# A change to a kernel

A Trainium2 kernel in raw Bass. Each change is traced through the code before it is run; then its result is given, and at the end why.

## The inputs

The reference program's inputs, by name, type and shape:

~~~text
L0_attn_hidden_states: float32 [8, 512, 128]
L0_attn_Wq: float32 [128, 128]
L0_attn_Wk: float32 [128, 128]
L0_attn_Wv: float32 [128, 128]
L0_attn_Wg: float32 [128, 128]
L0_attn_Wo: float32 [128, 128]
L0_attn_lepe_w: float32 [128, 1, 5]
L0_attn_lepe_b: float32 [128]
L0_ffn_shared_gate: float32 [256, 128]
L0_ffn_shared_up: float32 [256, 128]
L0_ffn_shared_down: float32 [128, 256]
L0_ffn_gate_w: float32 [8, 128, 256]
L0_ffn_up_w: float32 [8, 128, 256]
L0_ffn_down_w: float32 [8, 256, 128]
L0_ffn_router_w: float32 [8, 128]
L0_ffn_routing_bias: float32 [8]
~~~

## The kernel

This version passes the check below. Parts that the changes do not touch are left out, as marked.

~~~python
from contextlib import ExitStack
import numpy as np
import concourse.bass as bass
from concourse import mybir
P = 128
ALU = mybir.AluOpType
ACT = mybir.ActivationFunctionType
AX = mybir.AxisListType
F32 = mybir.dt.float32
F32R = mybir.dt.float32r
I32 = mybir.dt.int32
B, S, D = 8, 512, 128
T = S // P
NH, DK = 8, 16
E = 8
NE = E + 1
I = 256
HALVES = I // P
STEPS = NE * HALVES
ROUTED = E * HALVES
TAPS = 5
PAD = TAPS // 2
HR = 6
WD = 4
VW = D + 2
LAG = 4
# ... lines 27 to 31 left out
def build(nc, x, wq, wqp, wk, wv, wg, wo, lepe_w, lepe_b, sgate, sup, sdown, gate_w, up_w, down_w,
          router, rbias, cos_f, sin_f, cos_t, sin_t, blockmask, headmask, expand, tri, ident_in, out):
    with ExitStack() as ctx:
        def sb(name, shape, dt=F32):
            return ctx.enter_context(nc.sbuf_tensor(name, shape, dt))
        def ps(name):
            return ctx.enter_context(nc.psum_tensor(name, [P, 512], F32))
        def sem(name):
            return ctx.enter_context(nc.semaphore(name))
        gate_ps = [ps(f"gate_ps{i}") for i in range(2)]
        up_ps = [ps(f"up_ps{i}") for i in range(3)]
# ... lines 43 to 49 stand in the diff
        raw_attn = sb("raw_attn", [P, NA * D + E])
        aw_hi = sb("aw_hi", [P, NA * D + E], F32R)
        aw_lo = sb("aw_lo", [P, NA * D + E], F32R)
        Q, QP, K, V, G = [slice(i * D, (i + 1) * D) for i in range(NA)]
        R = slice(NA * D, NA * D + E)
        wo_sb = sb("wo_sb", [P, D])
        taps = sb("taps", [P, TAPS])
        tap_bias = sb("tap_bias", [P, 1])
        rbias_sb = sb("rbias_sb", [P, E])
        cosf = sb("cosf", [P, S])
        sinf = sb("sinf", [P, S])
        cost = sb("cost", [P, T, DK])
        sint = sb("sint", [P, T, DK])
        bmask = sb("bmask", [P, D])
        hmask = sb("hmask", [P, NH])
        expd = sb("expd", [T * NH, T, D])
        tri_sb = sb("tri_sb", [P, E, E])
        ident = sb("ident", [P, P])
        x_ln = sb("x_ln", [P, T, D])
        x_res = sb("x_res", [P, T, D])
        x1 = sb("x1", [P, T, D])
        x2 = sb("x2", [P, T, D])
        x3 = sb("x3", [P, T, D])
        xn = {l: sb(f"xn{l}", [P, T, D]) for l in (1, 2, 3)}
        xt_hi = {l: sb(f"xt_hi{l}", [P, S], F32R) for l in (1, 2, 3)}
        xt_lo = {l: sb(f"xt_lo{l}", [P, S], F32R) for l in (1, 2, 3)}
# ... lines 76 to 91 left out
        wT = {l: sb(f"wT{l}", [T * E, P]) for l in (1, 3)}
        w_bc = {l: sb(f"w_bc{l}", [P, E, S]) for l in (1, 3)}
        g = sb("g", [P, 3, S])
        gw = sb("gw", [P, 3, S])
        h = sb("h", [P, 2, S])
        h_hi = sb("h_hi", [P, HR, S], F32R)
        h_lo = sb("h_lo", [P, HR, S], F32R)
        yT = sb("yT", [P, S])
# ... lines 100 to 107 stand in the diff
        vsum = sb("vsum", [P, 1])
        ogate = sb("ogate", [P, S])
        kv_bd = sb("kv_bd", [P, D])
        ks_bd = sb("ks_bd", [P, NH])
        den = sb("den", [P, T * NH])
        rden = sb("rden", [P, T * NH])
# ... lines 114 to 125 stand in the diff
        pads_set = sem("pads_set")
        gate_ready, up_ready, silu_done, gw_done = sem("gate_ready"), sem("up_ready"), sem("silu_done"), sem("gw_done")
        h_done, hi_done, lo_done, down_done = sem("h_done"), sem("hi_done"), sem("lo_done"), sem("down_done")
        acc_copied = sem("acc_copied")
        ln_link = {l: sem(f"ln_link{l}") for l in (1, 2, 3)}
        xn_done = {l: sem(f"xn_done{l}") for l in (1, 2, 3)}
        xnT_ready = {l: sem(f"xnT_ready{l}") for l in (1, 2, 3)}
        xt_hi_done = {l: sem(f"xt_hi_done{l}") for l in (1, 2, 3)}
        xt_lo_done = {l: sem(f"xt_lo_done{l}") for l in (1, 2, 3)}
        logits_ready = {l: sem(f"logits_ready{l}") for l in (1, 3)}
        clamped = {l: sem(f"clamped{l}") for l in (1, 3)}
        sig_done = {l: sem(f"sig_done{l}") for l in (1, 3)}
        route_link = {l: sem(f"route_link{l}") for l in (1, 3)}
        wtok_done = {l: sem(f"wtok_done{l}") for l in (1, 3)}
        wT_ready = {l: sem(f"wT_ready{l}") for l in (1, 3)}
        wT_copied = {l: sem(f"wT_copied{l}") for l in (1, 3)}
        w_stored = {l: sem(f"w_stored{l}") for l in (1, 3)}
        w_bc_loaded = {l: [sem(f"w_bc_loaded{l}_{i}") for i in range(WD)] for l in (1, 3)}
        y_tok_ready = {l: sem(f"y_tok_ready{l}") for l in (1, 3)}
        x1_done, x2_done, x3_done, x3_free = sem("x1_done"), sem("x2_done"), sem("x3_done"), sem("x3_free")
        q_ready, qp_ready, k_ready, vT_ready, v_ready, og_ready = (sem(n) for n in (
            "q_ready", "qp_ready", "k_ready", "vT_ready", "v_ready", "og_ready"))
        q_cos_done, q_sin_done, q_rot_done = sem("q_cos_done"), sem("q_sin_done"), sem("q_rot_done")
        k_copied, k_link, k_rot_done = sem("k_copied"), sem("k_link"), sem("k_rot_done")
        tap_done = sem("tap_done")
        vT_done, v_tok_done, og_done = sem("vT_done"), sem("v_tok_done"), sem("og_done")
        kv_ready, kv_bd_done, den_ready, den_link = sem("kv_ready"), sem("kv_bd_done"), sem("den_ready"), sem("den_link")
        rden_done, rdenT_ready, rdenT_done, rbc_ready, rbc_done = (sem(n) for n in (
            "rden_done", "rdenT_ready", "rdenT_done", "rbc_ready", "rbc_done"))
        conv0_done, conv_link, num_ready, att_done = sem("conv0_done"), sem("conv_link"), sem("num_ready"), sem("att_done")
        o_sum_done, oT_done, proj_ready = sem("o_sum_done"), sem("oT_done"), sem("proj_ready")
        def wait(eng, s, value):
            if not isinstance(value, int) or value > 0:
                eng.wait_ge(s, value)
        def F1(c):
            return 1, c, (0 if isinstance(c, int) and c == 0 else 2 * c - 1)
        def F2(c):
# ... lines 163 to 180 stand in the diff
                wait(sp, xn_done[1], c)
                sp.dma_start(x_ln[:], x[c].rearrange("(t p) d -> p t d", p=P)).then_inc(x_ln_loaded, 16)
# ... lines 183 to 246 stand in the diff
        def _(pe):
            def product3(dst, w_h, w_l, m_h, m_l, start, stop):
                pe.matmul(dst, w_h, m_h, start=start, stop=False)
                pe.matmul(dst, w_l, m_h, start=False, stop=False)
# ... lines 251 to 256 stand in the diff
                if isinstance(p[2], int) and p[2] == 0 and half == 0:
# ... lines 258 to 268 stand in the diff
                pe.wait_ge(lo_done, n)
                if k == 0:
                    wait(pe, acc_copied, p[2])
                at = slice(2 * I + half * D, 2 * I + half * D + D)
                product3(down_ps[:], w_hi[:, e, at], w_lo[:, e, at], h_hi[:, k % HR, :], h_lo[:, k % HR, :],
                         k == 0, k == STEPS - 1).then_inc(down_done, 1)
            def turn(l, src, ready, value, bank, free, done):
                def piece():
# ... lines 277 to 279 left out
                    for t in range(T):
                        mm = pe.transpose(bank[:, t * P:(t + 1) * P], src(t), ident[:])
                    mm.then_inc(done, 1)
                return piece
            def xn_turn(l, c, bank, *free):
                return turn(l, lambda t: xn[l][:, t, :], xn_done[l], c + 1, bank, free, xnT_ready[l])
            def y_turn(l, p, bank, *free):
                return turn(l, lambda t: yT[:, t * P:(t + 1) * P], acc_copied, p[2] + 1, bank, free,
                            y_tok_ready[l])
            def logits(l, c, bank, *free):
                def piece():
                    pe.wait_ge(xt_lo_done[l], c + 1)
                    for s, v in free:
# ... lines 293 to 299 stand in the diff
            def w_turn(l, c, bank, *free):
                def piece():
                    pe.wait_ge(wtok_done[l], c + 1)
                    for s, v in free:
                        wait(pe, s, v)
                    pe.transpose(bank[0:T * E, 0:P], wtok[l][:].rearrange("p e t -> p (e t)"),
                                 ident[:]).then_inc(wT_ready[l], 1)
                return piece
            def project(c, w, bank, done, *free):
                def piece():
                    pe.wait_ge(xt_lo_done[2], c + 1)
                    for s, v in free:
                        wait(pe, s, v)
                    product3(bank[:], aw_hi[:, w], aw_lo[:, w], xt_hi[2][:], xt_lo[2][:],
                             True, True).then_inc(done, 1)
# ... lines 315 to 348 left out
                def piece():
                    pe.wait_ge(rden_done, c + 1)
                    for s, v in free:
                        wait(pe, s, v)
                    pe.transpose(bank[0:T * NH, 0:P], rden[:], ident[:]).then_inc(rdenT_ready, 1)
# ... lines 354 to 364 left out
                def piece():
                    pe.wait_ge(kv_bd_done, c + 1)
                    pe.wait_ge(q_rot_done, c + 1)
                    for s, v in free:
                        wait(pe, s, v)
                    pe.matmul(bank[:], kv_bd[:], q_rot[:], start=True, stop=True).then_inc(num_ready, 1)
# ... lines 371 to 386 left out
            def attn1(c, prev1, prev0, *before_xn2):
# ... lines 388 to 395 left out
            def attn2(c, *before_den):
                return (kv(c, m0, (v_tok_done, c + 1)),
                        denominators(c, m1, (og_done, c + 1), *before_den),
                        rden_turn(c, m0, (kv_bd_done, c + 1)),
# ... lines 400 to 442 stand in the diff
                n = count(p, k)
                act.wait_ge(gate_ready, n)
                wait(act, h_done, n - 3)
                nc.scalar.activation(g[:, k % 3, :], gate_ps[k % 2][:], ACT.Silu).then_inc(silu_done, 1)
            def round_h(p, k):
                n = count(p, k)
                act.wait_ge(h_done, n)
                wait(act, down_done, n - HR)
                nc.scalar.activation(h_hi[:, k % HR, :], h[:, k % 2, :], ACT.Copy).then_inc(hi_done, 1)
            def copy(dst, src, ready, value, done, *free):
                def piece():
                    act.wait_ge(ready, value)
                    for s, v in free:
                        wait(act, s, v)
                    nc.scalar.activation(dst, src, ACT.Copy).then_inc(done, 1)
                return piece
# ... lines 459 to 465 stand in the diff
                    nc.scalar.activation(rt[l][:, 0], lneg[l][:], ACT.Silu)
                    nc.scalar.activation(rt[l][:, 1], lpos[l][:], ACT.Tanh, scale=0.5).then_inc(sig_done[l], 1)
                return piece
            def copy_wT(l, c, bank):
                return copy(wT[l][:], bank[0:T * E, 0:P], wT_ready[l], c + 1, wT_copied[l],
                            (w_stored[l], 16 * c))
            def values_T(c):
                def piece():
                    act.wait_ge(vT_ready, c + 1)
                    wait(act, conv_link, 4 * c)
                    wait(act, att_done, c)
                    nc.scalar.activation(vT[:, PAD:PAD + S], misc[1][:], ACT.Copy,
                                         accum_out=vsum[:]).then_inc(vT_done, 1)
# ... lines 479 to 482 left out
            def first_tap(c):
                def piece():
                    act.wait_ge(vT_done, c + 1)
                    wait(act, o_sum_done, c)
                    nc.scalar.activation(conv, vT[:, 0:S], ACT.Identity, bias=tap_bias[:, 0:1],
                                         scale=taps[:, 0:1]).then_inc(conv0_done, 1)
                return piece
            def tap(c, j):
                def piece():
                    if j > 1:
                        act.wait_ge(conv_link, 4 * c + j - 1)
# ... lines 494 to 510 stand in the diff
                      15: (tap(i, 1),), 16: (tap(i, 2),), 17: (tap(i, 3),)}
                if n is not None:
# ... lines 513 to 543 stand in the diff
            def weigh(p, k):
                l, c, before = p
                n, e = count(p, k), k // HALVES - 1
                if e < 0:
                    return
                if k % HALVES == 0 and e % (E // WD) == 0:
# ... lines 550 to 556 stand in the diff
                    pool.wait_ge(q_sin_done, c + 1)
                    wait(pool, num_ready, c)
                    nc.gpsimd.tensor_tensor(q_rot[:], qc[:], qs[:], ALU.add).then_inc(q_rot_done, 1)
                return piece
# ... lines 561 to 573 stand in the diff
                    nc.gpsimd.tensor_tensor(heads(ks_, half, DK), heads(k_tok, 0, half), table(sint, half, DK),
# ... lines 575 to 581 stand in the diff
                    if j == 1:
                        pool.wait_ge(conv0_done, c + 1)
                    pool.wait_ge(tap_done, 4 * c + j)
                    if j > 1:
# ... lines 586 to 608 stand in the diff
            def chain(s, base):
                made = []
                def link(issue):
                    n = len(made)
                    def piece():
                        if n:
                            dve.wait_ge(s, base + n)
                        issue().then_inc(s, 1)
# ... lines 617 to 620 left out
            def hidden(p, k):
# ... lines 622 to 632 left out
            def cut_h(p, k):
                n = count(p, k)
                dve.wait_ge(hi_done, n)
                v.tensor_tensor(h_lo[:, k % HR, :], h[:, k % 2, :], h_hi[:, k % HR, :].bitcast(F32),
                                ALU.subtract).then_inc(lo_done, 1)
            def ln(l, c, src, ready, value):
# ... lines 639 to 658 left out
                newton = ()
# ... lines 660 to 665 left out
                def normalize():
                    dve.wait_ge(ln_link[l], (c + 1) * LN_LINKS)
                    wait(dve, xnT_ready[l], c)
                    for t in range(T):
                        ins = v.tensor_scalar(xn[l][:, t, :], src[:, t, :], mv[:, t, 0:1], rstd[:, t:t + 1],
                                              ALU.subtract, ALU.mult)
                    ins.then_inc(xn_done[l], 1)
                return moments, root + newton, (normalize,)
# ... lines 674 to 680 stand in the diff
                link = chain(route_link[l], c * ROUTE_LINKS)
                L, neg, pos, pt = lg[l], lneg[l], lpos[l], rt[l]
                mine = pr[l][:].rearrange("p t (e o) -> p t e o", o=1).to_broadcast([P, T, E, E])
# ... lines 684 to 690 left out
                def clamp():
                    dve.wait_ge(route_link[l], c * ROUTE_LINKS + 1)
                    v.tensor_scalar(neg[:], L[:], -1.0, None, ALU.min)
                    v.tensor_scalar(pos[:], L[:], -1.0, None, ALU.max).then_inc(clamped[l], 1)
# ... lines 695 to 738 left out
                def piece():
                    dve.wait_ge(ready, c + 1)
                    wait(dve, q_rot_done, c)
                    v.tensor_tensor(dst[:], bank[:], table[:], ALU.mult).then_inc(done, 1)
                return piece
            def mask_kv(c, bank):
                def piece():
                    dve.wait_ge(kv_ready, c + 1)
                    wait(dve, num_ready, c)
                    v.tensor_tensor(kv_bd[:], bank[:, 0:D], bmask[:], ALU.mult)
                    v.tensor_scalar(ks_bd[:], hmask[:], bank[:, D:D + 1], None, ALU.mult).then_inc(kv_bd_done, 1)
# ... lines 750 to 758 left out
            def attend(c, bank):
                def piece():
                    dve.wait_ge(num_ready, c + 1)
                    dve.wait_ge(rbc_done, c + 1)
                    dve.wait_ge(vT_done, c + 1)
                    wait(dve, oT_done, c)
                    v.scalar_tensor_tensor(out=att, in0=bank[:], scalar=vsum[:, 0:1], in1=rden_bc[:],
                                           op0=ALU.add, op1=ALU.mult).then_inc(att_done, 1)
                return piece
            def apply_gate(c):
                def piece():
                    dve.wait_ge(att_done, c + 1)
                    dve.wait_ge(conv_link, 4 * c + 4)
                    v.tensor_tensor(att, att, conv, ALU.add).then_inc(o_sum_done, 1)
                    dve.wait_ge(o_sum_done, c + 1)
                    dve.wait_ge(og_done, c + 1)
# ... lines 775 to 798 stand in the diff
                      9: (cut_xn(2, i, misc[1]),),
                      12: (q_part(i, misc[0], cosf, qc, q_ready, q_cos_done),),
                      12.5: (q_part(i, misc[1], sinf, qs, qp_ready, q_sin_done),),
                      16.5: (mask_kv(i, misc[0]),)}
                if n is not None:
                    (m, newton, norm), r = ln(1, n, x_ln, x_ln_loaded, 16 * n + 16), route(1, n, misc[0])
                    at[0.5], at[1], at[1.5] = m, newton[0:2], newton[2:5]
                    at[2], at[2.5], at[3], at[3.5] = newton[5:7], newton[7:9], newton[9:], norm
# ... lines 807 to 855 stand in the diff
    inv = (f(1.0) / f(10000.0) ** (np.arange(0, DK, 2, dtype=f) / f(DK))).astype(f)
    freq = np.arange(S, dtype=f)[:, None] * inv[None, :]
# ... lines 858 to 862 left out
    expand = np.zeros((T * NH, T, D), f)
# ... lines 864 to 866 left out
    return {
        "cos_f": np.ascontiguousarray(np.tile(cos, (1, NH)).T), "sin_f": np.ascontiguousarray(np.tile(sin, (1, NH)).T),
# ... lines 869 to 899 left out
~~~

## The check

Each version is built for the chip and then run in the instruction-level simulator with its race detector on. The run must end, and the outputs must be finite and agree with the reference within bounds. A version can fail by a data race, a semaphore race, a deadlock, NaN or inf, wrong values, a read of memory that it has not written, or a refusal by the build. The simulator fills memory that was never written with NaN and refuses most reads of bytes that still belong to an earlier tile.

## Change 1, to the kernel above

~~~diff
--- before.py
+++ after.py
@@ -43,7 +43,7 @@
         down_ps = ps("down_ps")
         misc = [ps(f"misc{i}") for i in range(2)]
         EW = 3 * I
-        raw = sb("raw_weights", [P, 3, EW])
+        raw = sb("raw_weights", [P, E // 2, EW])
         w_hi = sb("w_hi", [P, NE, EW], F32R)
         w_lo = sb("w_lo", [P, NE, EW], F32R)
         NA = 5
@@ -100,8 +100,6 @@
         qc = sb("qc", [P, S])
         qs = sb("qs", [P, S])
         q_rot = sb("q_rot", [P, S])
-        k_tok = sb("k_tok", [P, T, D])
-        ks_ = sb("ks", [P, T, D])
         k_rot = sb("k_rot", [P, T, D])
         v_tok = sb("v_tok", [P, T, VW])
         vT = sb("vT", [P, S + 2 * PAD])
@@ -114,12 +112,17 @@
         rdenT = sb("rdenT", [T * NH, P])
         rden_bc = sb("rden_bc", [P, S])
         spare = raw[:].rearrange("p r n -> p (r n)")
-        conv = spare[:, 0:S]
-        tapped = spare[:, S:2 * S]
-        att = spare[:, 2 * S:3 * S]
-        oT = spare[:, 3 * S:4 * S]
+        conv, tapped, att, oT, k_tok, ks_ = [spare[:, n * S:(n + 1) * S] for n in range(6)]
+        k_tok, ks_ = [ap.rearrange("p (t d) -> p t d", t=T) for ap in (k_tok, ks_)]
+        early = w_bc[1][:].rearrange("p e n -> p (e n)")[:, 0:(1 + E // 2) * EW].rearrange("p (r n) -> p r n", n=EW)
+        def uncut(e, n=1):
+            if e == 0:
+                return early[:, E // 2:]
+            e -= 1
+            return early[:, e:e + n] if e < E // 2 else raw[:, e - E // 2:e - E // 2 + n]
         w_dram = {l: nc.dram_tensor(f"w_scratch{l}", [B, T * E, P], F32).ap() for l in (1, 3)}
-        w_loaded = [sem(f"w_loaded{i}") for i in range(3)]
+        w_loaded = [sem(f"w_loaded{i}") for i in range(1 + E // 2)]
+        router_loaded, router_hi_done, router_lo_done = sem("router_loaded"), sem("router_hi_done"), sem("router_lo_done")
         attn_loaded, const_loaded, ident_loaded = sem("attn_loaded"), sem("const_loaded"), sem("ident_loaded")
         x_ln_loaded, x_res_loaded = sem("x_ln_loaded"), sem("x_res_loaded")
         w_hi_done, w_lo_done, attn_hi_done, attn_lo_done = sem("w_hi_done"), sem("w_lo_done"), sem("attn_hi_done"), sem("attn_lo_done")
@@ -163,18 +166,47 @@
             return 3, c, (2 * B - 1 if isinstance(c, int) and c == B - 1 else 2 * c + 2)
         def count(p, k):
             return p[2] * STEPS + k + 1
-        def run_phase(pieces, cur, prev, front, back, back_lag):
+        def side(l, c):
+            if isinstance(c, int) and (l, c) in ((1, 0), (3, B - 1)):
+                return 4 - l
+            return l
+        def every(p):
+            return [(p, k) for k in range(STEPS)]
+        def spaced(p, first, slots):
+            work = [None] * STEPS
+            for n, slot in enumerate(slots):
+                work[slot] = (p, first + n)
+            return work
+        def last(p, end=STEPS):
+            return [(p, k) for k in range(end - LAG, end)]
+        WIDE = ((0, 1, 2, 3, 5, 7, 9, 11, 13, 15, 17), (2, 4, 7, 9, 11, 14, 16))
+        FIRST = len(WIDE[0])
+        assert FIRST + len(WIDE[1]) == STEPS
+        def run_phase(pieces, work, before, front, back, back_lag):
+            steps = before + [step for step in work if step]
+            n = len(before)
             for k in range(STEPS):
-                if cur:
-                    front(cur, k)
-                j = k - back_lag
-                if back and j >= 0 and cur:
-                    back(cur, j)
-                if back and j < 0 and prev:
-                    back(prev, STEPS + j)
+                if work[k]:
+                    front(*work[k])
+                    if back and n >= back_lag:
+                        back(*steps[n - back_lag])
+                    n += 1
                 for piece in pieces.get(k, ()):
                     piece()
         block = ctx.enter_context(nc.Block())
+        aw_raw = raw_attn[:, 0:NA * D]
+        router_raw = raw_attn[:, R]
+        def spread_weights(eng, l, c, p_before):
+            wait(eng, wT_copied[l], c + 1)
+            eng.dma_start(w_dram[l][c], wT[l][:]).then_inc(w_stored[l], 16)
+            wait(eng, w_stored[l], 16 * c + 16)
+            if p_before is not None:
+                wait(eng, gw_done, p_before[2] * ROUTED + ROUTED)
+            rows = T * E // WD
+            for i in range(WD):
+                eng.dma_start(w_bc[side(l, c)][:, i * E // WD:(i + 1) * E // WD].rearrange("p e n -> p (e n)"),
+                              w_dram[l][c, i * rows:(i + 1) * rows].rearrange("(o r) n -> o (r n)", o=1)
+                              .to_broadcast([P, rows * P])).then_inc(w_bc_loaded[l][i], 16)
         @block.sync
         def _(sp):
             def load_x_ln(c):
@@ -183,64 +215,56 @@
             def load_x_res(c):
                 wait(sp, x1_done, c)
                 sp.dma_start(x_res[:], x[c].rearrange("(t p) d -> p t d", p=P)).then_inc(x_res_loaded, 16)
-            def spread_weights(l, c, p_before):
-                wait(sp, wT_copied[l], c + 1)
-                sp.dma_start(w_dram[l][c], wT[l][:]).then_inc(w_stored[l], 16)
-                wait(sp, w_stored[l], 16 * c + 16)
-                if p_before is not None:
-                    wait(sp, gw_done, p_before[2] * ROUTED + ROUTED)
-                rows = T * E // WD
-                for i in range(WD):
-                    sp.dma_start(w_bc[l][:, i * E // WD:(i + 1) * E // WD].rearrange("p e n -> p (e n)"),
-                                 w_dram[l][c, i * rows:(i + 1) * rows].rearrange("(o r) n -> o (r n)", o=1)
-                                 .to_broadcast([P, rows * P])).then_inc(w_bc_loaded[l][i], 16)
             def store(c):
                 wait(sp, x3_done, c + 1)
                 sp.dma_start(out[c].rearrange("(t p) d -> p t d", p=P), x3[:]).then_inc(x3_free, 16)
             sp.sem_inc(x3_free, 16)
             load_x_ln(0)
+            sp.dma_start(router_raw, router).then_inc(router_loaded, 16)
             sp.dma_start(ident[:], ident_in).then_inc(ident_loaded, 16)
-            for o, w in enumerate((wq, wqp, wk, wv, wg)):
-                sp.dma_start(raw_attn[:, o * D:(o + 1) * D], w).then_inc(attn_loaded, 16)
-            sp.dma_start(raw_attn[:, R], router).then_inc(attn_loaded, 16)
+            def load_weights(n, experts, gs, us, ds):
+                dst = uncut(experts.start, experts.stop - experts.start)
+                sp.dma_start(dst[:, :, 0:I], gs).then_inc(w_loaded[n], 16)
+                sp.dma_start(dst[:, :, I:2 * I], us).then_inc(w_loaded[n], 16)
+                for j in range(experts.stop - experts.start):
+                    sp.dma_start(dst[:, j, 2 * I:].rearrange("p (s d) -> p s d", s=HALVES),
+                                 ds[j].rearrange("(s p) d -> p s d", p=P)).then_inc(w_loaded[n], 16)
+            load_weights(0, slice(0, 1), sgate.rearrange("p (e n) -> p e n", e=1),
+                         sup.rearrange("p (e n) -> p e n", e=1), (sdown,))
             sp.dma_start(rbias_sb[:], rbias.rearrange("(o e) -> o e", o=1).to_broadcast([P, E])).then_inc(ident_loaded, 16)
             sp.dma_start(tri_sb[:].rearrange("p e j -> p (e j)"), tri.to_broadcast([P, E * E])).then_inc(ident_loaded, 16)
-            for e in range(NE):
-                wait(sp, w_lo_done, e - 2)
-                r = raw[:, e % 3]
-                gs, us, ds = (sgate, sup, sdown) if e == 0 else (gate_w[e - 1], up_w[e - 1], down_w[e - 1])
-                sp.dma_start(r[:, 0:I], gs).then_inc(w_loaded[e % 3], 16)
-                sp.dma_start(r[:, I:2 * I], us).then_inc(w_loaded[e % 3], 16)
-                sp.dma_start(r[:, 2 * I:].rearrange("p (s d) -> p s d", s=HALVES),
-                             ds.rearrange("(s p) d -> p s d", p=P)).then_inc(w_loaded[e % 3], 16)
-                if e == 1:
-                    for dst, src in ((wo_sb[:], wo), (taps[:], lepe_w.rearrange("d o k -> d (o k)")),
-                                     (tap_bias[:], lepe_b.rearrange("(d o) -> d o", o=1)),
-                                     (cosf[:], cos_f), (sinf[:], sin_f),
-                                     (cost[:], cos_t.rearrange("(t p) d -> p t d", p=P)),
-                                     (sint[:], sin_t.rearrange("(t p) d -> p t d", p=P)),
-                                     (bmask[:], blockmask), (hmask[:], headmask), (expd[:], expand)):
-                        sp.dma_start(dst, src).then_inc(const_loaded, 16)
-                if e == 2:
-                    spread_weights(1, 0, None)
+            for n in range(E // 2):
+                pair = slice(2 * n, 2 * n + 2)
+                load_weights(n + 1, slice(2 * n + 1, 2 * n + 3), gate_w[pair].rearrange("e p n -> p e n"),
+                             up_w[pair].rearrange("e p n -> p e n"), (down_w[2 * n], down_w[2 * n + 1]))
+            load_x_ln(1)
+            for o, w in enumerate((wq, wqp, wk, wv, wg)):
+                sp.dma_start(aw_raw[:, o * D:(o + 1) * D], w).then_inc(attn_loaded, 16)
             load_x_res(0)
-            load_x_ln(1)
-            spread_weights(1, 1, F1(0))
+            for dst, src in ((wo_sb[:], wo), (taps[:], lepe_w.rearrange("d o k -> d (o k)")),
+                             (tap_bias[:], lepe_b.rearrange("(d o) -> d o", o=1)),
+                             (cosf[:], cos_f), (sinf[:], sin_f),
+                             (cost[:], cos_t.rearrange("(t p) d -> p t d", p=P)),
+                             (sint[:], sin_t.rearrange("(t p) d -> p t d", p=P)),
+                             (bmask[:], blockmask), (hmask[:], headmask), (expd[:], expand)):
+                sp.dma_start(dst, src).then_inc(const_loaded, 16)
+            sp.wait_ge(w_lo_done, NE)
+            spread_weights(sp, 1, 1, None)
             load_x_res(1)
             load_x_ln(2)
-            spread_weights(3, 0, None)
+            spread_weights(sp, 3, 0, F1(0))
             def middle(i, last):
-                spread_weights(1, i + 1, F1(i))
+                spread_weights(sp, 1, i + 1, F1(i))
                 load_x_res(i + 1)
                 if not last:
                     load_x_ln(i + 2)
                 store(i - 1)
-                spread_weights(3, i, F2(i - 1))
+                spread_weights(sp, 3, i, F2(i - 1))
             with sp.Fori(1, B - 2) as i:
                 middle(i, False)
             middle(B - 2, True)
+            spread_weights(sp, 3, B - 1, F1(B - 1))
             store(B - 2)
-            spread_weights(3, B - 1, F2(B - 2))
             store(B - 1)
             sp.wait_ge(x3_free, 16 * B + 16)
         @block.tensor
@@ -251,6 +275,7 @@
                 return pe.matmul(dst, w_h, m_l, start=False, stop=stop)
             def gate_up(p, k):
                 l, c, _ = p
+                m_hi, m_lo = xt_hi[side(l, c)], xt_lo[side(l, c)]
                 n, e, half = count(p, k), k // HALVES, k % HALVES
                 if k == 0:
                     pe.wait_ge(xt_lo_done[l], c + 1)
@@ -258,11 +283,11 @@
                     pe.wait_ge(w_lo_done, e + 1)
                 wait(pe, silu_done, n - 2)
                 at = slice(half * P, half * P + P)
-                product3(gate_ps[k % 2][:], w_hi[:, e, at], w_lo[:, e, at], xt_hi[l][:], xt_lo[l][:],
+                product3(gate_ps[k % 2][:], w_hi[:, e, at], w_lo[:, e, at], m_hi[:], m_lo[:],
                          True, True).then_inc(gate_ready, 1)
                 wait(pe, h_done, n - 3)
                 at = slice(I + half * P, I + half * P + P)
-                product3(up_ps[k % 3][:], w_hi[:, e, at], w_lo[:, e, at], xt_hi[l][:], xt_lo[l][:],
+                product3(up_ps[k % 3][:], w_hi[:, e, at], w_lo[:, e, at], m_hi[:], m_lo[:],
                          True, True).then_inc(up_ready, 1)
             def down(p, k):
                 n, e, half = count(p, k), k // HALVES, k % HALVES
@@ -293,7 +318,7 @@
                         wait(pe, s, v)
                     for t in range(T):
                         tile = slice(t * P, (t + 1) * P)
-                        mm = product3(bank[:, t * E:(t + 1) * E], xt_hi[l][:, tile], xt_lo[l][:, tile],
+                        mm = product3(bank[:, t * E:(t + 1) * E], xt_hi[side(l, c)][:, tile], xt_lo[side(l, c)][:, tile],
                                       aw_hi[:, R], aw_lo[:, R], True, True)
                     mm.then_inc(logits_ready[l], 1)
                 return piece
@@ -400,43 +425,49 @@
                         rden_spread(c, m1, (den_link, c + 1)),
                         numerators(c, m0, (rdenT_done, c + 1)),
                         out_project(c, m0, (att_done, c + 1)),
-                        xn_turn(3, c, m1, (rbc_done, c + 1), (x3_done, c)),
+                        xn_turn(3, c, m1, (rbc_done, c + 1), *(((x3_done, c),) if side(3, c) == 3 else ())),
                         logits(3, c, m0, (x2_done, c + 1)),
                         )
-            def phase_a(i, cur, prev, o):
+            def phase_a(i, work, before, o):
                 a = attn2(i - 1)
                 at = {1: a[2:3], 2: a[3:5], 6: a[5:6], 10: a[6:7], 11: a[7:8], 17: (w_turn(3, i - 1, m1, (xt_lo_done[3], i)),)}
                 if o is not None:
                     at[5] = (y_turn(3, F2(o), m1, (rbc_done, i)),)
-                run_phase(at, cur, prev, gate_up, down, LAG)
-            def phase_b(i, cur, prev, n):
-                prev1 = (wT_copied[3], i)
-                prev0 = (clamped[1], i + 2) if n is not None else (clamped[3], i)
-                c = attn1(i, prev1, prev0, *(((xt_lo_done[1], i + 2),) if n is not None else ()))
+                run_phase(at, work, before, gate_up, down, LAG)
+            def phase_b(i, work, before, n):
+                if isinstance(i, int) and i == 0:
+                    free1, free0 = (wT_copied[1], 2), (clamped[1], 2)
+                else:
+                    free1, free0 = (wT_copied[3], i), (clamped[3], i) if n is None else (clamped[1], i + 2)
+                c = attn1(i, free1, free0, *(((xt_lo_done[1], i + 2),) if n is not None else ()))
                 a = attn2(i, *(((wT_copied[1], i + 2),) if n is not None else ()))
                 at = {4: c[0:1], 8: c[1:2], 9: c[2:3], 10: c[3:4], 11: c[4:5], 12: c[5:6], 13: c[6:7], 14: c[7:8],
                       15: a[0:1], 17: a[1:2]}
                 if n is not None:
                     r = prep1(n, i - 1)
                     at[5], at[7], at[16] = r[0:1], r[1:2], r[2:3]
-                run_phase(at, cur, prev, gate_up, down, LAG)
+                run_phase(at, work, before, gate_up, down, LAG)
             pe.wait_ge(ident_loaded, 48)
             xn_turn(1, 0, m1)()
+            pe.wait_ge(router_lo_done, 1)
+            logits(1, 0, m0)()
+            run_phase({3: (w_turn(1, 0, m1),), 7: (xn_turn(1, 1, m1, (wT_copied[1], 1)),),
+                       9: (logits(1, 1, m0, (clamped[1], 1)),), 17: (w_turn(1, 1, m1, (xt_lo_done[1], 2)),)},
+                      every(F1(0)), [], gate_up, down, LAG)
+            pe.wait_ge(const_loaded, 160)
             pe.wait_ge(attn_lo_done, 1)
-            logits(1, 0, m0)()
-            w_turn(1, 0, m1)()
-            run_phase({}, F1(0), None, gate_up, down, LAG)
-            pe.wait_ge(const_loaded, 160)
-            phase_b(0, None, F1(0), 1)
-            phase_a(1, F1(1), None, None)
+            phase_b(0, spaced(F1(1), 0, WIDE[0]), last(F1(0)), None)
+            phase_a(1, spaced(F1(1), FIRST, WIDE[1]), last(F1(1), FIRST), None)
             with pe.Fori(1, B - 1) as i:
-                phase_b(i, F2(i - 1), F1(i), i + 1)
-                phase_a(i + 1, F1(i + 1), F2(i - 1), i - 1)
-            phase_b(B - 1, F2(B - 2), F1(B - 1), None)
-            phase_a(B, None, F2(B - 2), B - 2)
-            run_phase({}, F2(B - 1), None, gate_up, down, LAG)
-            run_phase({}, None, F2(B - 1), gate_up, down, LAG)
-            y_turn(3, F2(B - 1), m1, (wT_copied[3], B))()
+                phase_b(i, every(F2(i - 1)), last(F1(i)), i + 1)
+                phase_a(i + 1, every(F1(i + 1)), last(F2(i - 1)), i - 1)
+            phase_b(B - 1, spaced(F2(B - 2), 0, WIDE[0]), last(F1(B - 1)), None)
+            phase_a(B, spaced(F2(B - 2), FIRST, WIDE[1]), last(F2(B - 2), FIRST), None)
+            run_phase({4: (y_turn(3, F2(B - 2), m1, (wT_copied[3], B)),)}, every(F2(B - 1)), last(F2(B - 2)),
+                      gate_up, down, LAG)
+            for step in last(F2(B - 1)):
+                down(*step)
+            y_turn(3, F2(B - 1), m1, (x3_done, B - 1))()
         @block.scalar
         def _(act):
             def silu(p, k):
@@ -459,7 +490,7 @@
             def copy_out(p, l):
                 return copy(yT[:], down_ps[:], down_done, p[2] * STEPS + STEPS, acc_copied)
             def round_xn(l, c, bank, *free):
-                return copy(xt_hi[l][:], bank[:], xnT_ready[l], c + 1, xt_hi_done[l], *free)
+                return copy(xt_hi[side(l, c)][:], bank[:], xnT_ready[l], c + 1, xt_hi_done[l], *free)
             def sigmoids(l, c):
                 def piece():
                     act.wait_ge(clamped[l], c + 1)
@@ -494,17 +525,17 @@
                     nc.scalar.activation(tapped, vT[:, j:j + S], ACT.Copy, scale=taps[:, j:j + 1]
                                          ).then_inc(tap_done, 1)
                 return piece
-            def phase_a(i, cur, prev, o):
+            def phase_a(i, work, before, o):
                 c = i - 1
                 at = {0: (tap(c, 4),), 1: (copy(rdenT[:], misc[0][0:T * NH, 0:P], rdenT_ready, c + 1, rdenT_done),),
                       3: (copy(rden_bc[:], misc[1][:], rbc_ready, c + 1, rbc_done),),
                       10: (round_xn(3, c, misc[1]),), 12: (sigmoids(3, c),), 17: (copy_wT(3, c, misc[1]),)}
                 if o is not None:
                     at[3] += (copy_out(F2(o), 3),)
-                run_phase(at, cur, prev, silu, round_h, 1)
-            def phase_b(i, cur, prev, n):
+                run_phase(at, work, before[-1:], silu, round_h, 1)
+            def phase_b(i, work, before, n):
                 at = {3: (copy_out(F1(i), 1),), 8: (round_xn(2, i, misc[1]),),
-                      9: (copy(k_tok[:].rearrange("p t d -> p (t d)"), misc[0][:], k_ready, i + 1, k_copied,
+                      9: (copy(k_tok.rearrange("p t d -> p (t d)"), misc[0][:], k_ready, i + 1, k_copied,
                                 (k_link, 2 * i)),),
                       12: (values_T(i),), 13: (values_tok(i), first_tap(i)),
                       14: (copy(ogate[:], misc[1][:], og_ready, i + 1, og_done, (oT_done, i)),),
@@ -513,31 +544,38 @@
                     at[5] = (round_xn(1, n, misc[1]),)
                     at[9] += (sigmoids(1, n),)
                     at[16] = (copy_wT(1, n, misc[1]),) + at[16]
-                run_phase(at, cur, prev, silu, round_h, 1)
+                run_phase(at, work, before[-1:], silu, round_h, 1)
             def cut_weights(e):
-                act.wait_ge(w_loaded[e % 3], 48 * (e // 3 + 1))
-                nc.scalar.activation(w_hi[:, e], raw[:, e % 3], ACT.Copy).then_inc(w_hi_done, 1)
-            act.wait_ge(attn_loaded, 96)
-            nc.scalar.activation(aw_hi[:], raw_attn[:], ACT.Copy).then_inc(attn_hi_done, 1)
+                def piece():
+                    n = (e + 1) // 2
+                    act.wait_ge(w_loaded[n], 64 if n else 48)
+                    nc.scalar.activation(w_hi[:, e], uncut(e)[:, 0], ACT.Copy).then_inc(w_hi_done, 1)
+                return piece
+            act.wait_ge(router_loaded, 16)
+            nc.scalar.activation(aw_hi[:, R], router_raw, ACT.Copy).then_inc(router_hi_done, 1)
+            cut_weights(0)()
             round_xn(1, 0, misc[1])()
-            cut_weights(0)
-            cut_weights(1)
+            cut_weights(1)()
             sigmoids(1, 0)()
-            cut_weights(2)
-            copy_wT(1, 0, misc[1])()
-            for e in range(3, NE):
-                cut_weights(e)
-            run_phase({}, F1(0), None, silu, round_h, 1)
+            cut_weights(2)()
+            cut_weights(3)()
+            run_phase({0: (copy_wT(1, 0, misc[1]),), 2: (cut_weights(4),), 4: (cut_weights(5),), 6: (cut_weights(6),),
+                       7: (round_xn(1, 1, misc[1]),), 8: (cut_weights(7),), 10: (cut_weights(8),),
+                       11: (sigmoids(1, 1),),
+                       12: (copy(aw_hi[:, 0:NA * D], aw_raw, attn_loaded, 80, attn_hi_done),),
+                       17: (copy_wT(1, 1, misc[1]),)}, every(F1(0)), [], silu, round_h, 1)
+            act.wait_ge(w_lo_done, NE)
             act.wait_ge(const_loaded, 160)
-            phase_b(0, None, F1(0), 1)
-            phase_a(1, F1(1), None, None)
+            phase_b(0, spaced(F1(1), 0, WIDE[0]), last(F1(0)), None)
+            phase_a(1, spaced(F1(1), FIRST, WIDE[1]), last(F1(1), FIRST), None)
             with act.Fori(1, B - 1) as i:
-                phase_b(i, F2(i - 1), F1(i), i + 1)
-                phase_a(i + 1, F1(i + 1), F2(i - 1), i - 1)
-            phase_b(B - 1, F2(B - 2), F1(B - 1), None)
-            phase_a(B, None, F2(B - 2), B - 2)
-            run_phase({}, F2(B - 1), None, silu, round_h, 1)
-            run_phase({}, None, F2(B - 1), silu, round_h, 1)
+                phase_b(i, every(F2(i - 1)), last(F1(i)), i + 1)
+                phase_a(i + 1, every(F1(i + 1)), last(F2(i - 1)), i - 1)
+            phase_b(B - 1, spaced(F2(B - 2), 0, WIDE[0]), last(F1(B - 1)), None)
+            phase_a(B, spaced(F2(B - 2), FIRST, WIDE[1]), last(F2(B - 2), FIRST), None)
+            run_phase({3: (copy_out(F2(B - 2), 3),)}, every(F2(B - 1)), last(F2(B - 2))[-1:], silu, round_h, 1)
+            for step in last(F2(B - 1))[-1:]:
+                round_h(*step)
             copy_out(F2(B - 1), 3)()
         @block.gpsimd
         def _(pool):
@@ -550,7 +588,8 @@
                     pool.wait_ge(w_bc_loaded[l][e * WD // E], 16 * c + 16)
                 pool.wait_ge(silu_done, n)
                 wait(pool, h_done, n - 3)
-                nc.gpsimd.tensor_tensor(gw[:, k % 3, :], g[:, k % 3, :], w_bc[l][:, e, :], ALU.mult).then_inc(gw_done, 1)
+                nc.gpsimd.tensor_tensor(gw[:, k % 3, :], g[:, k % 3, :], w_bc[side(l, c)][:, e, :],
+                                        ALU.mult).then_inc(gw_done, 1)
             def add_q(c):
                 def piece():
                     pool.wait_ge(q_cos_done, c + 1)
@@ -561,13 +600,13 @@
             def turn_k(c):
                 half = DK // 2
                 def heads(ap, a, b):
-                    return ap[:].rearrange("p t (h d) -> p t h d", h=NH)[:, :, :, a:b]
+                    return ap.rearrange("p t (h d) -> p t h d", h=NH)[:, :, :, a:b]
                 def table(ap, a, b):
                     return ap[:].rearrange("p t (o d) -> p t o d", o=1)[:, :, :, a:b].to_broadcast([P, T, NH, b - a])
                 def cos_part():
                     pool.wait_ge(k_copied, c + 1)
                     wait(pool, kv_ready, c)
-                    nc.gpsimd.tensor_tensor(heads(k_rot, 0, DK), heads(k_tok, 0, DK), table(cost, 0, DK), ALU.mult)
+                    nc.gpsimd.tensor_tensor(heads(k_rot[:], 0, DK), heads(k_tok, 0, DK), table(cost, 0, DK), ALU.mult)
                 def sin_part():
                     nc.gpsimd.tensor_tensor(heads(ks_, 0, half), heads(k_tok, half, DK), table(sint, 0, half),
                                             ALU.mult).then_inc(k_link, 1)
@@ -575,7 +614,7 @@
                                             ALU.mult).then_inc(k_link, 1)
                 def add_parts():
                     pool.wait_ge(k_link, 2 * c + 2)
-                    nc.gpsimd.tensor_tensor(k_rot[:], k_rot[:], ks_[:], ALU.add).then_inc(k_rot_done, 1)
+                    nc.gpsimd.tensor_tensor(k_rot[:], k_rot[:], ks_, ALU.add).then_inc(k_rot_done, 1)
                 return cos_part, sin_part, add_parts
             def add_tap(c, j):
                 def piece():
@@ -586,23 +625,24 @@
                         pool.wait_ge(conv_link, 4 * c + j - 1)
                     nc.gpsimd.tensor_tensor(conv, conv, tapped, ALU.add).then_inc(conv_link, 1)
                 return piece
-            def phase_a(i, cur, prev, o):
-                run_phase({0: (add_tap(i - 1, 3),), 1: (add_tap(i - 1, 4),)}, cur, prev, weigh, None, 0)
-            def phase_b(i, cur, prev, n):
+            def phase_a(i, work):
+                run_phase({0: (add_tap(i - 1, 3),), 1: (add_tap(i - 1, 4),)}, work, [], weigh, None, 0)
+            def phase_b(i, work):
                 k = turn_k(i)
                 run_phase({10: k[0:1], 11: k[1:2], 12: k[2:3], 14: (add_q(i),), 15: (add_tap(i, 1),), 17: (add_tap(i, 2),)},
-                          cur, prev, weigh, None, 0)
+                          work, [], weigh, None, 0)
             nc.gpsimd.memset(vT[:], 0.0)
             nc.gpsimd.memset(v_tok[:], 1.0).then_inc(pads_set, 1)
-            run_phase({}, F1(0), None, weigh, None, 0)
-            phase_b(0, None, F1(0), 1)
-            phase_a(1, F1(1), None, None)
+            spread_weights(pool, 1, 0, None)
+            run_phase({}, every(F1(0)), [], weigh, None, 0)
+            phase_b(0, spaced(F1(1), 0, WIDE[0]))
+            phase_a(1, spaced(F1(1), FIRST, WIDE[1]))
             with pool.Fori(1, B - 1) as i:
-                phase_b(i, F2(i - 1), F1(i), i + 1)
-                phase_a(i + 1, F1(i + 1), F2(i - 1), i - 1)
-            phase_b(B - 1, F2(B - 2), F1(B - 1), None)
-            phase_a(B, None, F2(B - 2), B - 2)
-            run_phase({}, F2(B - 1), None, weigh, None, 0)
+                phase_b(i, every(F2(i - 1)))
+                phase_a(i + 1, every(F1(i + 1)))
+            phase_b(B - 1, spaced(F2(B - 2), 0, WIDE[0]))
+            phase_a(B, spaced(F2(B - 2), FIRST, WIDE[1]))
+            run_phase({}, every(F2(B - 1)), [], weigh, None, 0)
         @block.vector
         def _(dve):
             v = nc.vector
@@ -674,7 +714,8 @@
             def cut_xn(l, c, bank):
                 def piece():
                     dve.wait_ge(xt_hi_done[l], c + 1)
-                    v.tensor_tensor(xt_lo[l][:], bank[:], xt_hi[l][:].bitcast(F32),
+                    m_hi, m_lo = xt_hi[side(l, c)], xt_lo[side(l, c)]
+                    v.tensor_tensor(m_lo[:], bank[:], m_hi[:].bitcast(F32),
                                     ALU.subtract).then_inc(xt_lo_done[l], 1)
                 return piece
             def route(l, c, bank):
@@ -775,24 +816,27 @@
                     wait(dve, proj_ready, c)
                     v.tensor_tensor(oT, att, ogate[:], ALU.mult).then_inc(oT_done, 1)
                 return piece
+            def x2_of(c):
+                return x2 if side(3, c) == 3 else x_ln
             def add_attention(c, bank):
                 def piece():
                     dve.wait_ge(proj_ready, c + 1)
-                    wait(dve, x3_done, c)
-                    v.tensor_tensor(x2[:].rearrange("p t d -> p (t d)"), bank[:],
+                    if side(3, c) == 3:
+                        wait(dve, x3_done, c)
+                    v.tensor_tensor(x2_of(c)[:].rearrange("p t d -> p (t d)"), bank[:],
                                     x1[:].rearrange("p t d -> p (t d)"), ALU.add).then_inc(x2_done, 1)
                 return piece
-            def phase_a(i, cur, prev, o):
+            def phase_a(i, work, before, o):
                 c = i - 1
-                (m, n, norm), r = ln(3, c, x2, x2_done, c + 1), route(3, c, misc[0])
+                (m, n, norm), r = ln(3, c, x2_of(c), x2_done, c + 1), route(3, c, misc[0])
                 at = {0: (invert(c, misc[1]),), 4: (attend(c, misc[0]),), 5: (apply_gate(c),),
                       7: (add_attention(c, misc[0]),), 7.5: m, 8: n[0:4], 8.5: n[4:6], 9: n[6:9], 9.5: n[9:] + norm,
                       11: (cut_xn(3, c, misc[1]),), 12: r[0], 13: r[1][0:2], 13.5: r[1][2:], 14: r[2][0:2],
                       14.5: r[2][2:], 15: r[3]}
                 if o is not None:
                     at[6] = (add_y(3, o, misc[1], x3, x2, x3_done, (x3_free, 16 * o + 16)),)
-                steps(at, cur, prev)
-            def phase_b(i, cur, prev, n):
+                run_steps(at, work, before)
+            def phase_b(i, work, before, n):
                 m, newton, norm = ln(2, i, x1, x1_done, i + 1)
                 at = {5: (add_y(1, i, misc[1], x1, x_res, x1_done, (x_res_loaded, 16 * i + 16), (x2_done, i)),),
                       5.5: m, 6: newton[0:3], 6.5: newton[3:6], 7: newton[6:9], 7.5: newton[9:] + norm,
@@ -807,49 +851,66 @@
                     at[6] = (cut_xn(1, n, misc[1]),) + at[6]
                     at[8.5] = r[0]
                     at[10], at[10.5], at[11], at[11.5], at[13] = r[1][0:2], r[1][2:], r[2][0:2], r[2][2:], r[3]
-                steps(at, cur, prev)
-            def steps(at, cur, prev):
+                run_steps(at, work, before)
+            def run_steps(at, work, before):
+                order = before + [step for step in work if step]
+                n = len(before)
                 for k in range(STEPS):
-                    for work, j, slot in ((hidden, k - 1, k), (cut_h, k - 2, k + 0.5)):
-                        if j >= 0 and cur:
-                            work(cur, j)
-                        if j < 0 and prev:
-                            work(prev, STEPS + j)
-                        for piece in at.get(slot, ()):
-                            piece()
+                    if work[k] and n >= 1:
+                        hidden(*order[n - 1])
+                    for piece in at.get(k, ()):
+                        piece()
+                    if work[k] and n >= 2:
+                        cut_h(*order[n - 2])
+                    for piece in at.get(k + 0.5, ()):
+                        piece()
+                    n += 1 if work[k] else 0
             def cut_weights(e):
-                dve.wait_ge(w_hi_done, e + 1)
-                v.tensor_tensor(w_lo[:, e], raw[:, e % 3], w_hi[:, e].bitcast(F32), ALU.subtract).then_inc(w_lo_done, 1)
+                def piece():
+                    dve.wait_ge(w_hi_done, e + 1)
+                    v.tensor_tensor(w_lo[:, e], uncut(e)[:, 0], w_hi[:, e].bitcast(F32), ALU.subtract).then_inc(w_lo_done, 1)
+                return piece
+            def cut_attn():
+                dve.wait_ge(attn_hi_done, 1)
+                v.tensor_tensor(aw_lo[:, 0:NA * D], aw_raw, aw_hi[:, 0:NA * D].bitcast(F32),
+                                ALU.subtract).then_inc(attn_lo_done, 1)
             for part in ln(1, 0, x_ln, x_ln_loaded, 16):
                 for piece in part:
                     piece()
-            dve.wait_ge(attn_hi_done, 1)
-            v.tensor_tensor(aw_lo[:], raw_attn[:], aw_hi[:].bitcast(F32), ALU.subtract).then_inc(attn_lo_done, 1)
+            dve.wait_ge(router_hi_done, 1)
+            v.tensor_tensor(aw_lo[:, R], router_raw, aw_hi[:, R].bitcast(F32), ALU.subtract).then_inc(router_lo_done, 1)
             cut_xn(1, 0, misc[1])()
-            cut_weights(0)
+            cut_weights(0)()
             dve.wait_ge(ident_loaded, 48)
             first_route = route(1, 0, misc[0])
             for piece in first_route[0]:
                 piece()
-            cut_weights(1)
             for part in first_route[1:]:
                 for piece in part:
                     piece()
-            for e in range(2, NE):
-                cut_weights(e)
-            steps({}, F1(0), None)
+            cut_weights(1)()
+            cut_weights(2)()
+            cut_weights(3)()
+            (m, newton, norm), r = ln(1, 1, x_ln, x_ln_loaded, 32), route(1, 1, misc[0])
+            run_steps({0: m + newton + norm, 2: (cut_weights(4),), 4: (cut_weights(5),), 6: (cut_weights(6),),
+                       8: (cut_xn(1, 1, misc[1]),), 8.5: (cut_weights(7),), 10: (cut_weights(8),), 10.5: r[0],
+                       12: r[1][0:2], 12.5: r[1][2:], 13: r[2][0:2], 13.5: r[2][2:], 14: r[3],
+                       16: (cut_attn,)}, every(F1(0)), [])
             dve.wait_ge(const_loaded, 160)
             dve.wait_ge(pads_set, 1)
-            phase_b(0, None, F1(0), 1)
-            phase_a(1, F1(1), None, None)
+            phase_b(0, spaced(F1(1), 0, WIDE[0]), last(F1(0))[-2:], None)
+            phase_a(1, spaced(F1(1), FIRST, WIDE[1]), last(F1(1), FIRST)[-2:], None)
             with dve.Fori(1, B - 1) as i:
-                phase_b(i, F2(i - 1), F1(i), i + 1)
-                phase_a(i + 1, F1(i + 1), F2(i - 1), i - 1)
-            phase_b(B - 1, F2(B - 2), F1(B - 1), None)
-            phase_a(B, None, F2(B - 2), B - 2)
-            steps({}, F2(B - 1), None)
-            steps({}, None, F2(B - 1))
-            add_y(3, B - 1, misc[1], x3, x2, x3_done, (x3_free, 16 * B))()
+                phase_b(i, every(F2(i - 1)), last(F1(i))[-2:], i + 1)
+                phase_a(i + 1, every(F1(i + 1)), last(F2(i - 1))[-2:], i - 1)
+            phase_b(B - 1, spaced(F2(B - 2), 0, WIDE[0]), last(F1(B - 1))[-2:], None)
+            phase_a(B, spaced(F2(B - 2), FIRST, WIDE[1]), last(F2(B - 2), FIRST)[-2:], None)
+            run_steps({6: (add_y(3, B - 2, misc[1], x3, x2, x3_done, (x3_free, 16 * B - 16)),)}, every(F2(B - 1)),
+                      last(F2(B - 2))[-2:])
+            hidden(F2(B - 1), STEPS - 1)
+            cut_h(F2(B - 1), STEPS - 2)
+            cut_h(F2(B - 1), STEPS - 1)
+            add_y(3, B - 1, misc[1], x3, x_ln, x3_done, (x3_free, 16 * B))()
     return nc
 def shape_constants():
     f = np.float32
~~~

### Trace

1. Hunks in order.
 - `raw` goes from 3 to 4 rows of 768. `k_tok` and `ks` stop being tensors and become views of `raw`.
 - `early` overlays `w_bc[1]`, and `uncut` maps an expert to its raw bytes. `w_loaded` becomes 5 semaphores, and three `router_*` semaphores are new.
 - `side` swaps buffer sets for (1,0) and (3,B-1). `run_phase` takes `work` and `before`. `spread_weights` now takes an engine.
 - SP: new load order, `wait_ge(w_lo_done, NE)`, and the spread order.
 - PE: `gate_up` and `logits` use `side`; prologue and epilogue are rewritten, with `w_turn(1, 0)` at slot 3.
 - ACT: `round_xn` uses `side`, `cut_weights` becomes pieces, and `copy_wT(1, 0)` sits at slot 0.
 - Pool: `weigh` uses `side`, and it issues spread (1,0).
 - DVE: `x2_of`, `run_steps`, `cut_attn`, and a rewritten prologue and epilogue.

2. Space and shapes. `raw` grows by 768*4 = 3072 bytes per partition, while `k_tok` and `ks` free 2*2048 = 4096, so the total falls. Six views of 512 need 3072 elements, and 4*768 = 3072. `early` needs 5*768 = 3840 of the 8*512 = 4096 elements in `w_bc[1]`. Everything fits.

3. Weight loads. `load_weights(0)` issues gs, us and one ds, which is 48; each pair issues gs, us and two ds, which is 64. `cut_weights(e)` has n=(e+1)//2: e=0 gives 0, e=1,2 give 1, e=7,8 give 4. It waits 48 or 64, the full totals. The Trainium skill's DMA page says that only the full count proves the data landed, and these waits use it. `uncut(1,2)` is early 0:2, `uncut(5,2)` is raw 0:2 and `uncut(7,2)` is raw 2:4. Producer and reader agree.

4. Does the broadcast for (1,1) overwrite uncut experts in `w_bc[1]`? SP does `sp.wait_ge(w_lo_done, NE)` first. Each increment follows a DVE subtraction that itself waited for `w_hi_done`, so both readers have finished. Spread (1,0) writes `w_bc[3]` through `side`. Spread (3,0) waits gw_done 16, the end of F1(0). That overlay is protected.

5. Could Pool's wait for `w_bc_loaded[1][i]` at 16 be met by SP's c=1 increments? SP's spread follows wT_copied 2, which ACT issues at slot 17 after `round_h(16)` waits h_done 17. By then weigh k=14, the last with such a wait, is past. The chain orders them.

6. Views in `raw`: `conv`, `tapped`, `k_tok` and `ks_` are first written in phase_b(0), `att` and `oT` in phase_a(1). ACT holds `act.wait_ge(w_lo_done, NE)` before it, and Pool's `k_tok` reads follow `k_copied`. No expert is still unread there.

7. Spaced work counts. phase_b(0): PE has 4 before plus 11 steps and issues 11 downs, F1(0) 14..17 and F1(1) 0..6. phase_a(1) starts with `last(F1(1), 11)`, which is 7..10, and issues 7..13; the loop starts with 14..17. ACT with one and DVE with two carry over in the same way. No step is lost or repeated.

8. The prologue on ACT, by hand. Before `run_phase`: router cut, cut 0, round_xn, cut 1, sigmoids, cut 2, cut 3. Then slot 0 runs the front, `silu(F1(0), 0)`, which waits gate_ready 1 and raises silu_done to 1. `back` needs n >= 1, so it is skipped. Then the piece `0: (copy_wT(1, 0, misc[1]),)` runs. Through `copy` it does `act.wait_ge(ready, value)`, that is wT_ready[1] >= 1. `silu(1)` belongs to slot 1, behind it.

9. The prologue on PE. After `xn_turn(1, 0, m1)` and `logits(1, 0, m0)`, slots run `gate_up(0)`, `gate_up(1)`, `gate_up(2)`, `gate_up(3)`, with pieces after the front of each slot. wT_ready[1] is raised only by `w_turn`, and `w_turn(1, 0, m1)` is the piece of slot 3, so it comes after `gate_up(3)`.

10. Can `gate_up(3)` issue before `silu(1)`? Its line is `wait(pe, silu_done, n - 2)` with n = count = 0*18+3+1 = 4, so it needs silu_done >= 2.
 - k=0: -1, no wait.
 - k=1: 0, no wait.
 - k=2: 1, met by `silu(0)`.
 - k=3: 2, which needs `silu(1)`.
 The line stands outside the `half == 0` condition, so k=3 does execute it.

11. The circle: PE at `gate_up(3)` waits for silu_done 2; ACT, holding `silu(1)`, waits at `copy_wT` for wT_ready[1] 1; that increment is on PE behind `gate_up(3)`. Does either engine pass its wait? The skill's PSUM page gives ScalarE a strict FIFO queue, and the TensorE page lets only LDWEIGHTS be pulled ahead, with matmuls in program order; a transpose is a matmul. Nothing else increments silu_done or wT_ready[1]. In the old version `w_turn(1, 0, m1)()` stood on PE before `run_phase`, and `copy_wT` stood on ACT before it, so there was no circle.

12. Is PE stopped sooner for another reason? `gate_up(2)` waits w_lo_done 2, from DVE's `cut_weights(1)` after route(1,0). The route needs sigmoids on ACT, issued before slot 0, and logits, issued before PE slot 0. w_hi 0..3 are all issued by ACT before slot 0. So PE does reach k=3, with silu_done at 1.

13. Remaining places. At k=3 Pool is blocked in its own `spread_weights(pool, 1, 0, None)` on wT_copied[1], and SP on w_lo_done 9, so neither can release the circle. The epilogue's `y_turn(3, F2(B - 2), ...)` at slot 4 follows the copy at slot 3, and x3_done B-1 = 7 matches seven `add_y` calls. `x2_of(7)` writes `x_ln`, whose last load was for c=7 and was normalised before. These hold.

14. Weighing. No race or unwritten read shows before the stop. The cycle between PE slot 3 and ACT slot 0 uses constant counts and occurs on every schedule, so the forecast is that the run stops in the first F1(0) phase with PE, ACT and Pool waiting for ever.

Verdict before the run: it deadlocks (chance of passing: 3 in 100).

### Result

The version deadlocked.

~~~text
DeadlockException: Deadlock detected!
simulate(): machine quiescent with 28 timeline(s) still parked — deadlock:
  core 0 I-2140: parked on SemWait { wait: SyncWait { sync_type: semaphore, id: 152, ant_name: Some("wT_ready1"), wait_mode: sem_ge_imm, wait_value: Some(1), wait_reg: None }, receive_overhead_ns: 8 }
  core 0 I-296: parked on SemWait { wait: SyncWait { sync_type: semaphore, id: 120, ant_name: Some("silu_done"), wait_mode: sem_ge_imm, wait_value: Some(2), wait_reg: None }, receive_overhead_ns: 29 }
[cut]
~~~

## Trying a fix

Step 11 found it. In the message, I-2140 is ACT's `copy_wT(1, 0, misc[1])` waiting for `wT_ready1` 1, and I-296 is PE's `gate_up(3)` waiting for `silu_done` 2. Moving `w_turn(1, 0, m1)` from PE slot 3 to slot 1 breaks the circle.

~~~diff
--- before.py
+++ after.py
@@ -452,5 +452,5 @@
             pe.wait_ge(router_lo_done, 1)
             logits(1, 0, m0)()
-            run_phase({3: (w_turn(1, 0, m1),), 7: (xn_turn(1, 1, m1, (wT_copied[1], 1)),),
+            run_phase({1: (w_turn(1, 0, m1),), 7: (xn_turn(1, 1, m1, (wT_copied[1], 1)),),
                        9: (logits(1, 1, m0, (clamped[1], 1)),), 17: (w_turn(1, 1, m1, (xt_lo_done[1], 2)),)},
                       every(F1(0)), [], gate_up, down, LAG)
~~~

`gate_up(0)` and `gate_up(1)` need no `silu_done`, so `w_turn` is reached. Its `wtok_done[1]` comes from the route, which DVE issues before `cut_weights(1)` and which needs only PE and ACT work ahead of slot 0. ACT then passes to `silu(1)`. No count or space changes. The later slots pair up when followed by hand; the main risk is a second fault in the rewritten phases or left-out lines. Chance of passing: 87 in 100.

The patched version stopped with an error in the simulator.

~~~text
RuntimeError: Attempt to update semaphore #156 w_stored1 but it's being used by a software dma
~~~

### A second try, on top of the first

The first circle is gone: nothing is parked any more, and a fault that it hid now shows. `w_stored1` is the semaphore of `w_stored[1]`. The change issues the spread for (1, 0) by `spread_weights(pool, 1, 0, None)`, a software DMA, so Pool's increments tie up that semaphore; `spread_weights(sp, 1, 1, None)` then makes SP's hardware DMA update the same one, which is refused. The four `w_bc_loaded[1][i]` are shared in the same way and would likely be refused next. All DMAs on one of these semaphores must come from one kind of queue. Issuing (1, 0) from SP mends all five with every count kept. Separate semaphores for Pool would shift the `16 * c` counts in `copy_wT` and `weigh`. It goes after SP's constant loads and before `sp.wait_ge(w_lo_done, NE)`, so no load waits behind it.

~~~diff
--- before.py
+++ after.py
@@ -249,4 +249,5 @@
                              (bmask[:], blockmask), (hmask[:], headmask), (expd[:], expand)):
                 sp.dma_start(dst, src).then_inc(const_loaded, 16)
+            spread_weights(sp, 1, 0, None)
             sp.wait_ge(w_lo_done, NE)
             spread_weights(sp, 1, 1, None)
@@ -634,5 +635,4 @@
             nc.gpsimd.memset(vT[:], 0.0)
             nc.gpsimd.memset(v_tok[:], 1.0).then_inc(pads_set, 1)
-            spread_weights(pool, 1, 0, None)
             run_phase({}, every(F1(0)), [], weigh, None, 0)
             phase_b(0, spaced(F1(1), 0, WIDE[0]))
~~~

All updates of `w_stored[1]` and `w_bc_loaded[1]` now come from SP, with unchanged totals. SP's wait for `wT_copied[1]` 1 needs only loads already issued, and `weigh` from k = 2 waits for 16 as before. SP's c = 1 increments still follow `wT_copied[1]` 2, which comes after those waits. No space changes. What remains is the risk of a race or wrong value in the later rewritten phases. Chance of passing: 85 in 100.

The patched version passed the check.

The pass confirms that both faults are cured together: the move alone ended in the semaphore refusal, and the patched version was not run on a chip. The patch gives up issuing spread (1, 0) from Pool. Slot 2 for `w_turn` on PE, or slot 1 for `copy_wT` on ACT, would also break the circle by the counts. "No load waits behind it" is false: `load_x_res(1)` and `load_x_ln(2)` do. "Nothing is parked any more" is more than an error that stopped the run can show.

## Why change 1 failed

The first fault rests on the in-order issue that step 11 takes from the skill pages: a wait holds back every later matmul or activation on its engine. The first kernel had both calls before their `run_phase`, which protected them.

The second is a refusal by the simulator of an update to a semaphore that a software DMA is using. The message names no engine; that the refused update is SP's is read from the code. The Trainium skill's DMA page makes a DMA issued from GpSimd software-generated and one from SP hardware-generated. Before the change SP issued every spread.

A chip would hang too on the first fault: the PSUM page gives ScalarE a strict FIFO, and TensorE pulls only LDWEIGHTS ahead. Not run on a chip.

The trace in hindsight. The forecast of a deadlock was right, and steps 8 to 11 decided it. The trace missed the second fault. Step 1 lists that Pool issues spread (1, 0), and step 5 sets SP's increments of `w_bc_loaded[1][i]` beside those for c=0, but it asks only whether a count could be met too early, not whether both issuers may update one semaphore. Step 5 also leans on the left-out body of `hidden` for the link from gw_done to h_done, without saying so. Recounted: phase_b(0) issues 4+7=11 downs; `add_y` of layer 3 runs seven times before the last; waits in `weigh` fall at k=2, 6, 10, 14. The patched version keeps the overlay, the views and the carried steps, and they pass this check.

To carry over. When a producer piece and its consumer piece are moved into the slots of pipelined phases on two in-order engines, write down the count each engine has reached just before its piece, and check that the producer's slot needs no count that the consumer raises only after its own wait. When a DMA moves to another engine, also list every other DMA that updates its semaphores, and check that software and hardware DMAs do not share one.
